# A change to a kernel

A Trainium2 kernel in raw Bass. Each change is traced through the code before it is run; then its result is given, and at the end why.

## The inputs

The reference program's inputs, by name, type and shape:

~~~text
x: float32 [16, 32, 128]
ctx_768: float32 [16, 512, 96]
L0_xattn_W_d2v: float32 [128, 96]
L0_xattn_b_d2v: float32 [128]
L0_xattn_W_img: float32 [128, 128]
L0_xattn_b_img: float32 [128]
L0_xattn_W_txt: float32 [128, 128]
L0_xattn_b_txt: float32 [128]
L0_xattn_W_att0: float32 [64, 128]
L0_xattn_b_att0: float32 [64]
L0_xattn_W_att1: float32 [64, 128]
L0_xattn_b_att1: float32 [64]
L0_xattn_W_f1: float32 [512, 256]
L0_xattn_b_f1: float32 [512]
L0_xattn_W_f2: float32 [128, 512]
L0_xattn_b_f2: float32 [128]
L0_attn_W_q: float32 [128, 128]
L0_attn_W_k: float32 [32, 128]
L0_attn_W_v: float32 [32, 128]
L0_attn_W_o: float32 [128, 128]
L0_ffn_gate_w1: float32 [128, 128]
L0_ffn_gate_b1: float32 [128]
L0_ffn_gate_w2: float32 [8, 128]
L0_ffn_gate_b2: float32 [8]
L0_ffn_W1: float32 [512, 128]
L0_ffn_b1: float32 [512]
L0_ffn_W2: float32 [128, 512]
L0_ffn_b2: float32 [128]
L0_ffn_TW1: float32 [8, 512, 128]
L0_ffn_Tb1: float32 [8, 512]
L0_ffn_TW2: float32 [8, 128, 512]
L0_ffn_Tb2: float32 [8, 128]
L1_xattn_Wq: float32 [128, 128]
L1_xattn_bq: float32 [128]
L1_xattn_Wk: float32 [96, 128]
L1_xattn_bk: float32 [128]
L1_xattn_Wv: float32 [96, 128]
L1_xattn_bv: float32 [128]
L1_xattn_Wo: float32 [128, 128]
L1_xattn_bo: float32 [128]
L1_attn_Wq: float32 [128, 128]
L1_attn_bq: float32 [128]
L1_attn_Wk: float32 [128, 128]
L1_attn_bk: float32 [128]
L1_attn_Wv: float32 [128, 128]
L1_attn_bv: float32 [128]
L1_attn_Wm: float32 [128, 128]
L1_attn_bm: float32 [128]
L1_ffn_w_freq_real: float32 [128, 128]
L1_ffn_w_freq_imag: float32 [128, 128]
L1_ffn_bias: float32 [128]
~~~

## The kernel

This version passes the check below. Parts that the changes do not touch are left out, as marked.

~~~python
import numpy as np
import concourse.bass as bass
from concourse import mybir
from contextlib import ExitStack
B, S, D = 16, 32, 128
P, DC = 512, 96
N = B * S
T = N // 128
CP = B * P
NCH = CP // 512
FF = 512
FC = FF // 128
E = 8
E1 = E + 1
H, HD = 16, 8
R = 4
LN_EPS = 1e-5
HEAD_SCALE = float(HD) ** -0.5
OFFSET = 1152.0
MAGIC = 1.5 * 2.0 ** 23 + 0x6400 + 128
ROUND = 1.5 * 2.0 ** 23
F16_TOP = 2048.0
MAX_FACTOR = 1024.0
MAX_FACTOR_PAIR = float(np.full(2, MAX_FACTOR, np.float16).view(np.float32)[0])
CLIP = 10000.0
X_COLS = {"d2v": (0, 128), "img": (128, 128), "txt": (256, 128), "att0": (384, 64),
          "att1": (448, 64), "f1": (512, 1024), "f2": (1536, 512)}
X_COUNT = [DC * D, D * D, D * D, D * 64, D * 64, 2 * D * FF, FF * D]
A_NAMES = ["q0", "k0", "v0", "o0", "gate1", "wo", "q1", "k1", "v1", "m1", "wr", "wi", "wk", "wv"]
A_COL = {n: 128 * i for i, n in enumerate(A_NAMES)}
A_WQR = 128 * len(A_NAMES)
A_G2 = A_WQR + 512
A_END = A_G2 + E
C_ID, C_COS, C_SIN = 0, 128, 192
C_HM, C_RM, C_MK0, C_MK1 = 256, 260, 264, 392
C_DC, C_DS, C_DCN, C_DSN, C_CNT = 520, 648, 776, 904, 1032
C_END = 1040
K_D2V, K_IMG, K_ATT, K_F1, K_G1, K_Z = 0, 1, 2, 3, 7, 8
K_BK, K_BV, K_BQR = 9, 10, 11
K_Q1, K_K1, K_V1 = 15, 16, 17
K_B1, K_TB1 = 18, 22
K_END = K_TB1 + FC * E
R_TXT, R_A0, R_A1, R_F2, R_BO, R_BM, R_FB, R_B2, R_G2 = (128 * i for i in range(9))
R_BQ = R_G2 + E
R_END = R_BQ + 128
Y_BANK = ((6, 7, 0), (1, 2, 3))
def perceiver(nc, x_in, ctx_in, wx_in, wa_in, w1_in, w2_in, const_in, cols_in, rows_in, factors_in, out):
    f32, bf16, f16 = mybir.dt.float32, mybir.dt.bfloat16, mybir.dt.float16
    ALU, ACT, AX = mybir.AluOpType, mybir.ActivationFunctionType, mybir.AxisListType.X
    ctx = ExitStack()
    with ctx:
        def sb(name, shape, dt=f32):
            return ctx.enter_context(nc.sbuf_tensor(name, shape, dt))
        def sem(name):
            return ctx.enter_context(nc.semaphore(name))
        cx = sb("cx", [128, CP])
        yq = sb("yq", [128, CP])
        big = sb("big", [128, 2, CP])
        w1 = sb("w1", [128, E1 * FF])
        wa = sb("wa", [128, A_END])
        sa = sb("sa", [128, 2048 + B * R * 36])
        tern = sb("tern", [128, 2048], bf16)
        cst = sb("cst", [128, C_END])
        cols = sb("cols", [128, K_END])
        rows = sb("rows", [128, R_END])
        ones = sb("ones", [128, 128])
        identh = sb("identh", [128, 128], f16)
        mparts = sb("mparts", [128, 2, R, 3], f16)
        mrest = sb("mrest", [128, 2, R])
        identb = sb("identb", [128, 128], bf16)
        maskb = sb("maskb", [128, 2, 128], bf16)
        noff = sb("noff", [128, 128], bf16)
        x = sb("x", [128, T, D])
        xn = sb("xn", [128, T, D])
        tmp = sb("tmp", [128, T, D])
        fused = sb("fused", [128, T, D])
        xT = sb("xT", [128, N])
        qTs = sb("qTs", [128, N])
        bn = sb("bn", [128, T, 6])
        mv = sb("mv", [128, T, 2])
        veps = sb("veps", [128, T])
        rstd = sb("rstd", [128, T])
        mhalf = sb("mhalf", [128, T])
        sm = sb("sm", [128, 464])
        diag = sb("diag", [128, 128])
        avg = sb("avg", [128, B])
        avgq = sb("avgq", [128, B])
        avgb = sb("avgb", [128, B], bf16)
        qb = sb("qb", [128, T, D], bf16)
        qT = sb("qT", [128, N], bf16)
        csum = sb("csum", [128, B])
        meanv = sb("meanv", [128, B])
        flags = sb("flags", [128, 2], mybir.dt.int32)
        gbc = sb("gbc", [128, E, B])
        gtok = sb("gtok", [128, T, E])
        mb1 = sb("mb1", [128, FC, B])
        mix = sb("mix", [128, 512])
        lin = sb("lin", [128, 128])
        PS = ctx.enter_context(nc.psum_tensor("PS", [128, 8, 512], f32))
        kv_off = xT[:, 0:128]
        wx = sa[:, 0:2048]
        ft = mix[:, 256:512].rearrange("p (a b) -> p a b", a=2)
        kexp = sa[:, 0:2048].rearrange("p (h n) -> p h n", h=4)
        vexp = sa[:, 2048:].rearrange("p (b r c) -> p b r c", b=B, r=R)
        zz = sa[:, 0:E * N].rearrange("p (e n) -> p e n", e=E)
        work = w1[:, FF:FF + 2048].rearrange("p (r n) -> p r n", r=4)
        wt = w1[:, FF + 2048:FF + 4096].rearrange("p (r n) -> p r n", r=4)
        xrep = w1[:, FF + 2048:FF + 4096]
        nd = w1[:, FF + 2048:FF + 3072].rearrange("p (v n) -> p v n", v=2)
        w2 = yq[:, 0:FC * E1 * D].rearrange("p (c e d) -> p c e d", c=FC, e=E1)
        u = yq[:, FC * E1 * D:FC * E1 * D + FC * N].rearrange("p (c n) -> p c n", c=FC)
        qe = yq[:, 0:4096].bitcast(f16).rearrange("p (r b n) -> p r b n", r=R, b=B)
        pt8 = yq[:, 4096:8192].rearrange("p (s n) -> p s n", s=8)
        pt4 = w1[:, FF:FF + 2048].rearrange("p (s n) -> p s n", s=4)
        tb2 = tern[:, :].bitcast(f32)
        qs16 = tern[:, :].bitcast(f16).rearrange("p (r n) -> p r n", r=R)
        y16 = yq[:, :].bitcast(f16).rearrange("p (n two) -> p n two", two=2)[:, :, 0]
        khl = yq[:, :].bitcast(f16).rearrange("p (two n) -> p two n", two=2)
        kst = big[:, :, :].rearrange("p a n -> p (a n)").bitcast(f16).rearrange("p (r n) -> p r n", r=R)
        ident = cst[:, C_ID:C_ID + 128]
        hm = cst[:, C_HM:C_HM + 4]
        rm = cst[:, C_RM:C_RM + 4]
        M_V, M_G, M_SI, M_INV = 0, 20, 30, 40
        M_ABS, M_WS, M_TH, M_NTH = 50, 58, 66, 74
        M_SC = 82
        M_NMX, M_DEN, M_RD = 96, 104, 112
        M_Z4, M_RD64 = 124, 128
        M_AL, M_BE, M_ES, M_BKS, M_BQS, M_QB = 192, 193, 194, 195, 196, 200
        M_ABC = 204
        M_MX = 208
        M_HM = 224
        M_MAG, M_WA = 250, 251
        M_SAM = 256
        M_BND = 320
        M_LO, M_HI = M_BND + 6, M_BND + 7
        M_NAN = 336
        S_BANK, ST_BANK, M_BANK, O_BANK = (0, 1, 2), (3, 4), 7, (5, 6)
        def s1(i, n=1):
            return sm[:, i:i + n]
        KEYS_AFTER_ROUND = (((2, 2), (3, 3)), ((6, 2), (7, 3), (8, 4), (9, 5)))
        KEYS_IN_FF = ((10, 4), (11, 6), (12, 0), (13, 1), (14, 2), (15, 3))
        VALUES = (tuple((c, c % 4) for c in range(8)),
                  tuple((c, 4 + (c - 8) % 3) for c in range(8, 11)),
                  tuple((c, 5 + c % 2) for c in range(11, NCH)))
        LAG_T, LAG_O, ROWS_AT = 8, 13, 2
        VALUE_STEPS = [(b, r) for b in range(3) for r in range(1, R)][:len(VALUES[2])]
        P_BANK = (4, 6)
        MIX_BANK = (6, 7, 4, 5)
        def pt(i):
            return pt8[:, i % 12, :] if i % 12 < 8 else pt4[:, i % 12 - 8, :]
        def head_queries(r, h):
            return qe[0:96, r, :, 32 * h:32 * h + 32]
        def split_queries(r):
            return qs16[0:96, r, :].rearrange("p (b q) -> p b q", q=S)
        def col(i, n=1):
            return cols[:, i:i + n]
        def row(i, n=128):
            return rows[:, i:i + n]
        def A(name, p=128):
            return wa[0:p, A_COL[name]:A_COL[name] + 128]
        def TW(name):
            c, n = X_COLS[name]
            return tern[:, c:c + n]
        names = ["ld_x", "ld_wx", "ld_wa", "ld_w1", "ld_w2", "ld_cst", "ld_cols", "ld_rows", "ld_tb2", "kst_done",
                 "out_done", "consts", "casts", "wabs", "ws_ps", "ln_veps", "ln_rstd", "ln_out", "gm_diag", "gm_ps",
                 "ternary", "txt_q", "txt_tp", "txt_qT", "txt_ps", "fk_tok", "fk_tp", "fkT",
                 "scale_ready", "f2_scale", "vp_ev", "ft_ok", "ctx_sums", "clip_step", "flag_ok", "nan_ok", "quant_dve", "quant_act", "quant_pool", "ctx_mm", "ctx_ev",
                 "kv_off_ps", "kv_mm", "kv_ev", "sc_ps", "sc_max", "sc_exp", "sc_tp", "sc_tev", "sc_teva", "pv_ps", "pv_read",
                 "f1_in", "f1_tp", "f1_qT", "f1_ps", "f1_ev", "f2_qd", "f2_qa", "f2_ps", "x_up", "x_tile", "x_done", "k_plain", "k_evp",
                 "xt_ps", "xt_ev", "xrep_ok", "qk_ps", "q_ev", "k_evd", "k_eva", "v_ps", "v_ev", "vones", "sa_ps", "sa_sub", "sa_exp",
                 "sa_tp", "sa_tevd", "sa_teva", "sa_pv", "sa_o", "ot_ps", "ot_ev", "wo_ps",
                 "g_ps", "g_relu", "g_x", "g_bc_ps", "z_ready", "u_ps", "u_pre", "u_act", "y_ps", "y_used",
                 "kp_ps", "kp_h", "kp_l", "vp_ps", "bound_in", "bound_ps", "scales_ok", "root_in", "root",
                 "lq_ps", "lq_ev", "lq_low", "lq_e", "lq_e2", "lq_e3", "key_ones", "ls_ps", "ls_max", "ls_parts", "split", "sum_step", "ls_rows_ps", "ls_rows", "lt_raw", "lt_clipped",
                 "lt_ps", "lt_exp", "lo_ps", "den_sum", "nan_marks", "nan_max",
                 "ft_ps", "lin_ps", "lin_ok", "fin_ps", "dve_link", "act_link", "pool_link"]
        s = {n: sem(n) for n in names}
        ld_ws = [sem(f"ld_ws{e}") for e in range(1, E1)]
        ld_ctx = [sem(f"ld_ctx{i}") for i in range(8)]
        block = ctx.enter_context(nc.Block())
        def chunk(c):
            return slice(512 * c, 512 * c + 512)
        def tile(t):
            return slice(128 * t, 128 * t + 128)
        @block.sync
        def _(sp):
            sp.dma_start(x[:, :, :], x_in.rearrange("(t p) d -> p t d", p=128)).then_inc(s["ld_x"], 16)
            sp.dma_start(cst[:, :], const_in).then_inc(s["ld_cst"], 16)
            sp.dma_start(wx, wx_in).then_inc(s["ld_wx"], 16)
            sp.dma_start(cols[:, :], cols_in).then_inc(s["ld_cols"], 16)
            w = CP // 8
            for i in range(8):
                sp.dma_start(cx[0:DC + 1, i * w:(i + 1) * w], ctx_in[:, i * w:(i + 1) * w]).then_inc(ld_ctx[i], 16)
            sp.dma_start(rows[:, :], rows_in[:, 0:R_END]).then_inc(s["ld_rows"], 16)
            sp.dma_start(wa[:, :], wa_in).then_inc(s["ld_wa"], 16)
            sp.dma_start(w1[:, 0:FF], w1_in[:, 0:FF]).then_inc(s["ld_w1"], 16)
            sp.wait_ge(s["f2_ps"], 1)
            sp.dma_start(tb2, rows_in[:, R_END:R_END + E * D]).then_inc(s["ld_tb2"], 16)
            sp.wait_ge(s["pv_ps"], 2 * T)
            sp.dma_start(big[96:99, :, :].rearrange("p a n -> p (a n)"), factors_in).then_inc(s["key_ones"], 16)
            sp.wait_ge(s["kp_h"], NCH)
            sp.wait_ge(s["kp_l"], NCH)
            for r in range(R):
                for part in range(3):
                    sp.dma_start(kst[32 * part:32 * part + 32, r, :],
                                 khl[32 * r:32 * r + 32, part % 2, :]).then_inc(s["kst_done"], 16)
            sp.wait_ge(s["kst_done"], 3 * R * 16)
            sp.dma_start(w2, w2_in.rearrange("p (c e d) -> p c e d", c=FC, e=E1)).then_inc(s["ld_w2"], 16)
            sp.wait_ge(s["sa_pv"], 1)
            for e in range(1, E1):
                sp.dma_start(w1[:, e * FF:(e + 1) * FF], w1_in[:, e * FF:(e + 1) * FF]).then_inc(ld_ws[e - 1], 16)
            for t in range(T):
                sp.wait_ge(s["x_done"], t + 1)
                sp.dma_start(out[128 * t:128 * t + 128, :], x[:, t, :]).then_inc(s["out_done"], 16)
            sp.wait_ge(s["out_done"], 16 * T)
        @block.gpsimd
        def _(pool):
            links = [0]
            def link(ins):
                links[0] += 1
                ins.then_inc(s["pool_link"], 1)
                pool.wait_ge(s["pool_link"], links[0])
            def rstd_of(n):
                pool.wait_ge(s["ln_veps"], n + 1)
                pool.tensor_tensor(rstd[:, :], veps[:, :], mhalf[:, :], ALU.pow).then_inc(s["ln_rstd"], 1)
            pool.memset(mhalf[:, :], -0.5)
            link(pool.memset(sm[:, :], 0.0))
            pool.memset(s1(M_MAG), MAGIC)
            pool.memset(s1(M_QB + 2), 0.5)
            pool.memset(noff[:, :], -OFFSET)
            pool.memset(ones[:, :], 1.0).then_inc(s["consts"], 1)
            rstd_of(0)
            pool.wait_ge(s["ld_cst"], 16)
            pool.tensor_copy(identb[:, :], ident)
            pool.tensor_copy(identh[:, :], ident)
            pool.tensor_copy(maskb[:, :, :], cst[:, C_MK0:C_MK0 + 256].rearrange("p (a b) -> p a b", a=2))\
                .then_inc(s["casts"], 1)
            def quantise(layer, src, pn):
                pool.wait_ge(s["scale_ready"], layer + 1)
                for c in range(1, NCH, 4):
                    pool.tensor_scalar(yq[0:pn, chunk(c)], src[0:pn, chunk(c)], sm[0:pn, M_INV + layer:M_INV + layer + 1],
                                       MAGIC, ALU.mult, ALU.add).then_inc(s["quant_pool"], 1)
            def last_keys_head(k):
                pool.wait_ge(s["k_plain"], k + 1)
                pool.tensor_scalar(kexp[:, 3, :], mix[:, :], hm[:, 3:4], 1.0, ALU.mult, ALU.mult).then_inc(s["k_evp"], 1)
            def value_ones(k):
                for b in range(B):
                    last = pool.tensor_copy(vexp[:, b, :, 32:36], rm.unsqueeze(1).broadcast_to([128, R, 4]))
                last.then_inc(s["vones"], 1)
            quantise(0, cx, DC)
            quantise(1, big[:, 0, :], 128)
            quantise(2, big[:, 0, :], 128)
            pool.wait_ge(s["root_in"], 1)
            pool.tensor_tensor(s1(M_QB + 1), s1(M_QB), s1(M_QB + 2), ALU.pow).then_inc(s["root"], 1)
            value_ones(0)
            rstd_of(1)
            last_keys_head(0)
            rstd_of(2)
            pool.wait_ge(s["u_ps"], FC)
            value_ones(1)
            rstd_of(3)
            for r in range(R):
                pool.wait_ge(s["lq_low"], r + 1)
                pool.tensor_scalar(head_queries(r, 3), split_queries(r), hm[0:96, 3:4], 1.0, ALU.mult, ALU.mult)\
                    .then_inc(s["lq_e3"], 1)
            rstd_of(4)
            last_keys_head(1)
            rstd_of(5)
        @block.scalar
        def _(act):
            links = [0]
            def link(ins):
                links[0] += 1
                ins.then_inc(s["act_link"], 1)
                act.wait_ge(s["act_link"], links[0])
            def affine(o, i, scale=1.0, bias=0.0, func=ACT.Identity, **kw):
                return nc.scalar.activation(o, i, func, bias=bias, scale=scale, **kw)
            act.wait_ge(s["ld_wx"], 16)
            act.wait_ge(s["consts"], 1)
            for n, (c, w) in enumerate(X_COLS.values()):
                last = nc.scalar.activation(big[:, 0, c:c + w], wx[:, c:c + w], ACT.Abs, accum_out=s1(M_ABS + n))
            last.then_inc(s["wabs"], 1)
            def quantise(layer, src, pn):
                act.wait_ge(s["scale_ready"], layer + 1)
                for c in range(3, NCH, 4):
                    affine(yq[0:pn, chunk(c)], src[0:pn, chunk(c)], scale=sm[0:pn, M_INV + layer:M_INV + layer + 1],
                           bias=sm[0:pn, M_MAG:M_MAG + 1]).then_inc(s["quant_act"], 1)
            def ctx_evacuate(layer, bias, with_sum=False):
                for c in range(NCH):
                    act.wait_ge(s["ctx_mm"], NCH * layer + c + 1)
                    kw = {"accum_out": avg[:, c:c + 1]} if with_sum else {}
                    affine(big[:, 0, chunk(c)], PS[:, c % 4, :], scale=s1(M_SC + layer), bias=bias, **kw)\
                        .then_inc(s["ctx_ev"], 1)
            for b in range(B):
                act.wait_ge(ld_ctx[b // 2], 16)
                last = affine(big[0:DC + 1, 1, chunk(b)], cx[0:DC + 1, chunk(b)], accum_out=csum[0:DC + 1, b:b + 1])
            last.then_inc(s["ctx_sums"], 1)
            quantise(0, cx, DC)
            act.wait_ge(s["ld_cols"], 16)
            ctx_evacuate(0, col(K_D2V))
            act.wait_ge(s["ld_wa"], 16)
            nc.scalar.activation(mix[:, 0:128], A("wk"), ACT.Abs)
            nc.scalar.activation(mix[:, 128:256].rearrange("p (r n) -> p r n", r=R),
                                 wa[:, A_WQR:A_WQR + 512].rearrange("p (r n) -> p r n", r=R)[:, :, 0:32],
                                 ACT.Square).then_inc(s["bound_in"], 1)
            act.wait_ge(s["ft_ps"], 1)
            nc.scalar.copy(ft[:, 0, :], PS[:, 4, 0:128])
            affine(ft[:, 1, :], PS[:, 4, 128:256], scale=-1.0).then_inc(s["ft_ok"], 1)
            act.wait_ge(s["txt_tp"], 1)
            nc.scalar.copy(qT[:, :], PS[:, 6, 0:256].bitcast(bf16)).then_inc(s["txt_qT"], 1)
            quantise(1, big[:, 0, :], 128)
            ctx_evacuate(1, col(K_IMG), True)
            act.wait_ge(s["lin_ps"], 1)
            nc.scalar.copy(lin[:, :], PS[:, 6, 384:512]).then_inc(s["lin_ok"], 1)
            quantise(2, big[:, 0, :], 128)
            ctx_evacuate(2, col(K_ATT))
            def key_high(c, bank):
                act.wait_ge(s["kp_ps"], c + 1)
                affine(khl[:, 0, chunk(c)], PS[:, bank, :], scale=s1(M_AL)).then_inc(s["kp_h"], 1)
            act.wait_ge(s["scales_ok"], 1)
            for j in range(2):
                act.wait_ge(s["fk_tp"], j + 1)
                affine(xT[:, :], PS[:, 7, :], scale=float(D) ** -0.5).then_inc(s["fkT"], 1)
                for t in range(T):
                    act.wait_ge(s["sc_max"], T * j + t + 1)
                    if j:
                        act.wait_ge(s["sc_tp"], t + 1)
                    nc.scalar.activation(work[:, t, :], PS[:, t, :], ACT.Exp, bias=s1(M_NMX + t),
                                         accum_out=s1(M_DEN + t)).then_inc(s["sc_exp"], 1)
                for t in range(1, T, 2):
                    act.wait_ge(s["sc_tp"], T * j + t + 1)
                    nc.scalar.copy(wt[:, t, :], PS[:, 4 + t % 2, :]).then_inc(s["sc_teva"], 1)
                    key_high(4 * j + t // 2, t // 2)
                for c, bank in KEYS_AFTER_ROUND[j]:
                    key_high(c, bank)
            act.wait_ge(s["f1_tp"], 1)
            nc.scalar.copy(qT[:, :], PS[:, 6, 0:256].bitcast(bf16)).then_inc(s["f1_qT"], 1)
            for fc in range(FC):
                act.wait_ge(s["f1_ps"], fc + 1)
                affine(work[:, fc, :], PS[:, fc, :], scale=s1(M_SC + 5), bias=col(K_F1 + fc), func=ACT.Relu)\
                    .then_inc(s["f1_ev"], 1)
            for c, bank in KEYS_IN_FF[:2]:
# ... lines 343 to 348 left out
            def context_values(part, step=None):
                for c, bank in VALUES[part] if step is None else VALUES[part][step:step + 1]:
                    act.wait_ge(s["vp_ps"], c + 1)
                    nc.scalar.copy(cx[:, chunk(c)], PS[:, bank, :]).then_inc(s["vp_ev"], 1)
            context_values(0)
            def rows_to_features(n):
                act.wait_ge(s["xt_ps"], n)
                nc.scalar.copy(xT[:, :], PS[:, 7, :]).then_inc(s["xt_ev"], 1)
# ... lines 357 to 361 left out
                def values(half):
                    act.wait_ge(s["v_ps"], 2 * k + half + 1)
                    b0 = 8 * (1 - half)
                    src = PS[:, 4 + b0 // 4:6 + b0 // 4, :].rearrange("p a (b r c) -> p (a b) r c", b=4, r=R)
                    for h in range(4):
                        affine(vexp[:, b0:b0 + 8, :, 8 * h:8 * h + 8], src[:, :, :, 8 * h:8 * h + 8],
                               scale=rm[:, h:h + 1]).then_inc(s["v_ev"], 1)
# ... lines 369 to 416 left out
        def _(dve):
            V = nc.vector
            links = [0]
            def link(ins):
                links[0] += 1
                ins.then_inc(s["dve_link"], 1)
                dve.wait_ge(s["dve_link"], links[0])
# ... lines 424 to 453 left out
            def maximum_of(i):
                n_gmax[0] += 1
                dve.wait_ge(s["gm_ps"], n_gmax[0])
                link(V.tensor_reduce(s1(M_G + i), PS[:, 7, 0:128], AX, ALU.max))
            def scales_of(i, ws):
                link(V.tensor_scalar(s1(M_SI + i), s1(M_G + i), 1e-8, 1.0 / 127.0, ALU.max, ALU.mult))
                V.tensor_tensor(s1(M_SC + i), s1(ws), s1(M_SI + i), ALU.mult)
                return V.reciprocal(s1(M_INV + i), s1(M_SI + i))
            def global_scale(i, ncols, ws, meanwhile=None):
                if ncols > 1:
                    link(V.tensor_reduce(s1(M_V + 18), s1(M_V, ncols), AX, ALU.max))
                v = s1(M_V + 18) if ncols > 1 else s1(M_V)
                V.tensor_scalar(diag[:, :], ident, v, None, ALU.mult).then_inc(s["gm_diag"], 1)
                if meanwhile is not None:
                    meanwhile()
                maximum_of(i)
                return scales_of(i, ws)
            dve.wait_ge(s["ld_x"], 16)
            dve.wait_ge(s["consts"], 1)
            layer_norm(0, xn)
            link(V.tensor_reduce(s1(M_V), xn[:, :, :].rearrange("p t d -> p (t d)"), AX, ALU.max,
                                 apply_absolute_value=True))
            dve.wait_ge(s["ld_cst"], 16)
            V.tensor_scalar(diag[:, :], ident, s1(M_V), None, ALU.mult).then_inc(s["gm_diag"], 1)
            def ctx_maxima(i0, i1):
                for i in range(i0, i1):
                    w = CP // 8
                    dve.wait_ge(ld_ctx[i], 16)
                    last = V.tensor_reduce(sm[0:DC, M_V + i:M_V + i + 1], cx[0:DC, i * w:(i + 1) * w], AX, ALU.max,
                                           apply_absolute_value=True)
                return last
            def ternary_of(which):
                for n, (c, w) in enumerate(X_COLS.values()):
                    if n in which:
                        last = V.tensor_scalar(tern[:, c:c + w], wx[:, c:c + w], s1(M_NTH + n), None, ALU.is_lt)
                link(last)
                for n, (c, w) in enumerate(X_COLS.values()):
                    if n in which:
                        V.scalar_tensor_tensor(tern[:, c:c + w], wx[:, c:c + w], s1(M_TH + n), tern[:, c:c + w],
                                               ALU.is_gt, ALU.subtract).then_inc(s["ternary"], 1)
# ... lines 494 to 498 left out
            def weight_scales():
                dve.wait_ge(s["ws_ps"], 1)
                link(V.tensor_tensor(s1(M_WS, 7), PS[:, 6, 0:7], cst[:, C_CNT:C_CNT + 7], ALU.mult))
                link(V.tensor_scalar(s1(M_WS, 7), s1(M_WS, 7), 1e-5, None, ALU.max))
                V.tensor_scalar(s1(M_TH, 7), s1(M_WS, 7), 0.5, None, ALU.mult)
                V.tensor_copy(sm[0:64, M_WA:M_WA + 1], sm[0:64, M_WS + 3:M_WS + 4])
                V.tensor_copy(sm[64:128, M_WA:M_WA + 1], sm[64:128, M_WS + 4:M_WS + 5])
                link(V.tensor_scalar(s1(M_NTH, 7), s1(M_WS, 7), -0.5, None, ALU.mult))
                ternary_of((0,))
            for layer in range(3):
                src, pn = (cx, DC) if layer == 0 else (big[:, 0, :], 128)
                if layer:
                    for c in range(NCH):
                        dve.wait_ge(s["ctx_ev"], NCH * (layer - 1) + c + 1)
                        last = V.tensor_reduce(s1(M_V + c), big[:, 0, chunk(c)], AX, ALU.max, apply_absolute_value=True)
                    link(last)
                last = global_scale(layer, 8 if layer == 0 else NCH, (M_WS, M_WS + 1, M_WA)[layer],
                                    weight_scales if layer == 0 else None)
                last.then_inc(s["scale_ready"], 1)
                dve.wait_ge(s["scale_ready"], layer + 1)
                for c in range(0, NCH, 2):
                    V.tensor_scalar(yq[0:pn, chunk(c)], src[0:pn, chunk(c)], sm[0:pn, M_INV + layer:M_INV + layer + 1],
                                    MAGIC, ALU.mult, ALU.add).then_inc(s["quant_dve"], 1)
# ... lines 522 to 526 left out
                elif layer == 1:
# ... lines 528 to 530 left out
                    dve.wait_ge(s["txt_ps"], 1)
                    dve.wait_ge(s["ld_rows"], 16)
                    V.scalar_tensor_tensor(fused[:, :, :], PS[:, 5, :].rearrange("p (t d) -> p t d", t=T), s1(M_SC + 3),
                                           row(R_TXT).unsqueeze(1).broadcast_to([128, T, D]), ALU.mult, ALU.add)
            def bound_step(n):
                if n == 0:
# ... lines 537 to 561 left out
            dve.wait_ge(s["lin_ok"], 1)
            dve.wait_ge(s["ld_cols"], 16)
            for c in range(NCH):
                dve.wait_ge(s["kv_mm"], c + 1)
                V.tensor_tensor(big[:, 1, chunk(c)].rearrange("p (k n) -> p k n", k=4),
                                PS[:, 4 + c % 2, :].rearrange("p (k n) -> p k n", k=4),
                                kv_off.unsqueeze(1).broadcast_to([128, 4, 128]), ALU.add).then_inc(s["kv_ev"], 1)
                if c % 2:
                    bound_step(c // 2)
            def key_low(c, bank):
                dve.wait_ge(s["kp_h"], c + 1)
                V.scalar_tensor_tensor(khl[:, 1, chunk(c)], PS[:, bank, :], s1(M_AL), khl[:, 0, chunk(c)],
                                       ALU.mult, ALU.subtract).then_inc(s["kp_l"], 1)
            for j in range(2):
# ... lines 576 to 587 left out
                dve.wait_ge(s["fk_tok"], j + 1)
                V.scalar_tensor_tensor(fused[:, :, :], row(R_A0 + 128 * j).unsqueeze(1).broadcast_to([128, T, D]), 0.1,
                                       fused[:, :, :], ALU.mult, ALU.add)
                for t in range(0, T, 2):
# ... lines 592 to 612 left out
            for c, bank in ((5, 1),) + KEYS_AFTER_ROUND[1]:
                key_low(c, bank)
            V.tensor_tensor(x[:, :, :], x[:, :, :], row(R_F2).unsqueeze(1).broadcast_to([128, T, D]), ALU.add)
            for fc in range(FC):
                dve.wait_ge(s["f1_ev"], fc + 1)
# ... lines 618 to 632 left out
            pair = xn[:, :, :].rearrange("p t (n two) -> p t n two", two=2)
            cos = cst[:, C_COS:C_COS + 64].unsqueeze(1).broadcast_to([128, T, 64])
            sin = cst[:, C_SIN:C_SIN + 64].unsqueeze(1).broadcast_to([128, T, 64])
            V.tensor_tensor(fused[:, :, 0:64], pair[:, :, :, 0], cos, ALU.mult)
            V.tensor_tensor(tmp[:, :, 0:64], pair[:, :, :, 1], sin, ALU.mult)
# ... lines 638 to 641 left out
            def self_attention(k):
                dve.wait_ge(s["xt_ev"], (1, 4)[k])
                V.tensor_copy(xrep.rearrange("p (b h q) -> p b h q", b=B, h=4),
                              xT[:, :].rearrange("p (b q) -> p b q", q=S).unsqueeze(2).broadcast_to([128, B, 4, S]))\
                    .then_inc(s["xrep_ok"], 1)
                dve.wait_ge(s["qk_ps"], 2 * k + 2)
# ... lines 648 to 652 left out
                for r in range(R):
# ... lines 654 to 657 left out
                    V.tensor_tensor(work[:, r, :].rearrange("p (g n) -> p g n", n=S), sc,
                                    mx.unsqueeze(2).broadcast_to([128, 16, S]), ALU.subtract).then_inc(s["sa_sub"], 1)
                for r in (0, 2):
                    dve.wait_ge(s["sa_tp"], R * k + r + 1)
# ... lines 662 to 667 left out
                for a in range(2):
                    rd = s1(M_RD64 + 32 * a, 32).rearrange("p (g h) -> p g h", h=4).unsqueeze(3)\
                        .broadcast_to([128, 8, 4, HD])
                    last = V.tensor_tensor(tmp[:, 2 * a:2 * a + 2, :].rearrange("p t (r h d) -> p (t r) h d", r=R, h=4),
                                           pv[a][:, :, 0:32].rearrange("p g (h d) -> p g h d", h=4), rd, ALU.mult)
                last.then_inc(s["sa_o"], 1)
            def add_bias(r):
                link(V.tensor_tensor(x[:, :, :], x[:, :, :], row(r).unsqueeze(1).broadcast_to([128, T, D]), ALU.add))
            self_attention(0)
            layer_norm(2, xn, s["ln_out"], (s["wo_ps"], 0))
            dve.wait_ge(s["g_relu"], 1)
            link(V.tensor_reduce(s1(M_HM, 16), fused[:, :, :].rearrange("p t (b q) -> p (t b) q", q=S), AX, ALU.add))
            V.tensor_tensor(mix[:, 0:128].rearrange("p (e b) -> p e b", e=E),
                            wa[:, A_G2:A_G2 + E].unsqueeze(2).broadcast_to([128, E, B]),
                            s1(M_HM, 16).unsqueeze(1).broadcast_to([128, E, B]), ALU.mult).then_inc(s["g_x"], 1)
            dve.wait_ge(s["g_bc_ps"], 1)
            link(V.scalar_tensor_tensor(gbc[:, :, :], PS[:, 1, 0:128].rearrange("p (e b) -> p e b", e=E), 1.0 / S,
                                        row(R_G2, E).unsqueeze(2).broadcast_to([128, E, B]), ALU.mult, ALU.add))
            for e in range(E):
                V.tensor_tensor(zz[:, e, :].rearrange("p (b q) -> p b q", q=S), xT[:, :].rearrange("p (b q) -> p b q", q=S),
                                gbc[:, e, :].unsqueeze(2).broadcast_to([128, B, S]), ALU.mult).then_inc(s["z_ready"], 1)
            be = "p (c b e) -> p c b e"
            link(V.tensor_tensor(mix[:, :].rearrange(be, c=FC, b=B),
                                 gbc[:, :, :].rearrange("p e b -> p b e").unsqueeze(1).broadcast_to([128, FC, B, E]),
                                 col(K_TB1, FC * E).rearrange("p (c e) -> p c e", c=FC).unsqueeze(2)
                                 .broadcast_to([128, FC, B, E]), ALU.mult))
            link(V.tensor_reduce(mb1[:, :, :], mix[:, :].rearrange(be, c=FC, b=B), AX, ALU.add))
            link(V.tensor_tensor(mb1[:, :, :], mb1[:, :, :], col(K_B1, FC).unsqueeze(2).broadcast_to([128, FC, B]), ALU.add))
            te = "p (t e b) -> p t e b"
            link(V.tensor_tensor(mix[:, 0:128].rearrange(te, t=T, e=E),
                                 gbc[:, :, :].rearrange("p e (t b) -> p t e b", t=T),
                                 rm.unsqueeze(1).unsqueeze(1).broadcast_to([128, T, E, 4]), ALU.mult))
            link(V.tensor_reduce(gtok[:, :, :], mix[:, 0:128].rearrange(te, t=T, e=E), AX, ALU.add))
            add_bias(R_B2)
            dve.wait_ge(s["ld_tb2"], 16)
            for e in range(E):
                for t in range(T):
# ... lines 705 to 707 left out
                if e % 2:
                    fc = e // 2
                    dve.wait_ge(s["u_ps"], fc + 1)
                    V.tensor_tensor(u[:, fc, :].rearrange("p (b q) -> p b q", q=S),
                                    PS[:, 2 + fc, :].rearrange("p (b q) -> p b q", q=S),
                                    mb1[:, fc, :].unsqueeze(2).broadcast_to([128, B, S]), ALU.add).then_inc(s["u_pre"], 1)
            for t in range(T):
                for g in range(3):
# ... lines 716 to 740 left out
            def clip(i):
                sc = PS[:, S_BANK[i % 3], :]
                V.tensor_copy(mix[:, :], sc).then_inc(s["clip_step"], 1)
                dve.wait_ge(s["clip_step"], 3 * i + 1)
                V.tensor_tensor(mix[:, :], mix[:, :], mix[:, :], ALU.not_equal).then_inc(s["clip_step"], 1)
                dve.wait_ge(s["clip_step"], 3 * i + 2)
                V.tensor_reduce(s1(M_NAN + 64 + i), mix[:, :], AX, ALU.max)
                V.tensor_scalar(sc, sc, s1(M_LO), s1(M_HI), ALU.max, ALU.min).then_inc(s["clip_step"], 1)
                dve.wait_ge(s["clip_step"], 3 * i + 3)
            def clip_transposed(i):
                dve.wait_ge(s["lt_raw"], i + 1)
                sc = PS[:, ST_BANK[i % 2], :]
                V.tensor_scalar(sc, sc, s1(M_LO), s1(M_HI), ALU.max, ALU.min).then_inc(s["lt_clipped"], 1)
# ... lines 754 to 784 left out
            def sum_denominators(g):
                dve.wait_ge(s["lo_ps"], 2 * g + 2)
                V.tensor_reduce(s1(M_NAN + g), PS[:, O_BANK[g % 2], 256:512], AX, ALU.add).then_inc(s["den_sum"], 1)
# ... lines 788 to 833 left out
            for t in range(T):
                V.copy_predicated(qTs[:, tile(t)].rearrange("p (b q) -> p b q", q=S),
                                  flags[:, 1:2].unsqueeze(2).broadcast_to([128, 4, S]),
                                  meanv[:, 4 * t:4 * t + 4].unsqueeze(2).broadcast_to([128, 4, S]))\
                    .then_inc(s["nan_ok"], 1)
            layer_norm(4, xn, s["ln_out"], (s["wo_ps"], 1))
# ... lines 840 to 849 left out
        def _(pe):
            def mm(o, lhsT, rhs, start=True, stop=True, **kw):
                return nc.tensor.matmul(o, lhsT, rhs, start=start, stop=stop, **kw)
            n_gmax = [0]
            def spread_max():
                n_gmax[0] += 1
                pe.wait_ge(s["gm_diag"], n_gmax[0])
                mm(PS[:, 7, 0:128], ones[:, :], diag[:, :]).then_inc(s["gm_ps"], 1)
            def transpose_rows(bank, src, idm, f=None):
                for t in range(T):
                    o = PS[:, bank, tile(t)] if f is None else PS[:, bank, 0:256].bitcast(bf16)[:, tile(t)]
                    last = nc.tensor.transpose(o, src[:, t, :], idm)
                return last
# ... lines 863 to 866 left out
            def quantised(layer, c):
                if c % 2 == 0:
                    pe.wait_ge(s["quant_dve"], 8 * layer + c // 2 + 1)
                elif c % 4 == 1:
                    pe.wait_ge(s["quant_pool"], 4 * layer + c // 4 + 1)
                else:
                    pe.wait_ge(s["quant_act"], 4 * layer + c // 4 + 1)
            cosm, sinm = cst[:, C_DC:C_DC + 128], cst[:, C_DS:C_DS + 128]
            cosn, nsinn = cst[:, C_DCN:C_DCN + 128], cst[:, C_DSN:C_DSN + 128]
            att = tern[:, 384:512]
            noff4 = noff[:, :].unsqueeze(1).broadcast_to([128, 4, 128])
            for layer in range(3):
                w = (TW("d2v")[0:DC, :], TW("img"), att)[layer]
                pn = DC if layer == 0 else 128
                if layer == 1:
                    pe.wait_ge(s["ld_wa"], 16)
                    mm(PS[:, 4, 0:128], A("wr"), cosm, stop=False)
                    mm(PS[:, 4, 0:128], A("wi"), sinm, start=False)
# ... lines 885 to 905 left out
                pe.wait_ge(s["ternary"], 5 if layer else 1)
                for c in range(NCH):
                    quantised(layer, c)
                    if NCH * layer + c >= 4:
                        pe.wait_ge(s["ctx_ev"], NCH * layer + c - 3)
                    mm(PS[:, c % 4, :], w, y16[0:pn, chunk(c)], stop=False)
                    mm(PS[:, c % 4, :], w, noff4[0:pn], start=False).then_inc(s["ctx_mm"], 1)
# ... lines 913 to 919 left out
            def keys(c, bank):
                mm(PS[:, bank, :], wk, cx[0:DC + 1, chunk(c)]).then_inc(s["kp_ps"], 1)
            for j in range(2):
                pe.wait_ge(s["fk_tok"], j + 1)
                transpose_rows(7, tmp, ident).then_inc(s["fk_tp"], 1)
                pe.wait_ge(s["fkT"], j + 1)
                pe.wait_ge(s["ctx_ev"], 3 * NCH)
                pe.wait_ge(s["kv_ev"], NCH)
                for t in range(T):
                    if j:
                        pe.wait_ge(s["kp_l"], t + 1)
                    for b in range(4):
                        c = 128 * t + 32 * b
                        last = mm(PS[32 * b:32 * b + 32, t, :], xT[:, c:c + 32], big[:, 0, chunk(4 * t + b)])
                    last.then_inc(s["sc_ps"], 1)
                def transposed(t):
                    pe.wait_ge(s["sc_exp"], T * j + t + 1)
                    if t >= 2:
                        if t % 2:
                            pe.wait_ge(s["sc_teva"], 2 * j + 1)
                        else:
                            pe.wait_ge(s["sc_tev"], 2 * j + 1)
                    for k in range(4):
                        last = nc.tensor.transpose(PS[:, 4 + t % 2, tile(k)], work[:, t, tile(k)], ident)
                    last.then_inc(s["sc_tp"], 1)
                def mixed(t):
# ... lines 946 to 949 left out
                    for k in range(4):
                        for b in range(4):
                            c = 512 * (4 * t + b) + 128 * k + 64 * j
                            last = mm(PS[32 * b:32 * b + 32, MIX_BANK[t], 0:128],
                                      wt[:, t, 128 * k + 32 * b:128 * k + 32 * b + 32],
                                      big[:, 1, c:c + 64].unsqueeze(1).broadcast_to([128, 2, 64]),
                                      start=(k == 0), stop=(k == 3))
                    last.then_inc(s["pv_ps"], 1)
# ... lines 958 to 976 left out
            pe.wait_ge(s["ternary"], 7)
            avg_rows = avgb[:, :].unsqueeze(2).broadcast_to([128, B, S])
            for fc in range(FC):
                pe.wait_ge(s["kp_l"], 6 if fc < 2 else 5 + fc)
# ... lines 981 to 999 left out
            def context_values(part, step=None):
                for n, (c, bank) in enumerate(VALUES[part] if step is None else VALUES[part][step:step + 1]):
                    n += step or 0
                    if part == 0 and c < 4:
                        pe.wait_ge(s["kp_l"], 13 + c)
                    elif n >= (4, 3, 2)[part]:
                        pe.wait_ge(s["vp_ev"], c - (3, 2, 1)[part])
                    for k in range(4):
                        a = 512 * c + 128 * k
                        last = mm(PS[:, bank, tile(k)], cx[0:DC + 1, a:a + 128], wv)
                    last.then_inc(s["vp_ps"], 1)
            context_values(0)
            def rows_to_features(n, src):
                for t in range(T):
                    pe.wait_ge(s["ln_out"], T * (n - 1) + t + 1)
                    last = nc.tensor.transpose(PS[:, 7, tile(t)], src[:, t, :], ident)
                last.then_inc(s["xt_ps"], 1)
            def self_attention(k):
# ... lines 1018 to 1021 left out
                def values(half):
                    for b in range(8 * (1 - half), 8 * (2 - half)):
                        last = mm(PS[:, 4 + b // 4, tile(b % 4)],
                                  xrep[:, tile(b)], A(v))
                    last.then_inc(s["v_ps"], 1)
# ... lines 1027 to 1030 left out
                for r in range(R):
                    mm(PS[:, r, :], identb[:, :], maskb[:, k, :].unsqueeze(1).broadcast_to([128, 4, 128]), stop=False,
                       skip_group_check=True)
                pe.wait_ge(s["q_ev"], k + 1)
# ... lines 1035 to 1075 left out
            def hidden(fc, e):
                return mm(PS[:, 2 + fc, :], w1[:, FF * e + 128 * fc:FF * e + 128 * fc + 128],
                          zz[:, e - 1, :] if e else xT[:, :], start=(e == 0), stop=(e == E))
            pe.wait_ge(s["ld_w1"], 16)
            pe.wait_ge(s["vp_ev"], len(VALUES[0]) + len(VALUES[1]))
            hidden(0, 0)
# ... lines 1082 to 1086 left out
            for fc in range(FC):
# ... lines 1088 to 1092 left out
                last.then_inc(s["u_ps"], 1)
            pe.wait_ge(s["ld_w2"], 16)
            for t in range(T):
                if t >= 2:
# ... lines 1097 to 1110 left out
            def scores(i):
                b, r = i // R, i % R
                if i >= 3:
                    pe.wait_ge(s["ls_max"], i - 2)
                if b == 0:
                    pe.wait_ge(s["lq_ev"], r + 1)
                    pe.wait_ge(s["lq_e"], 2 * r + 2)
                    pe.wait_ge(s["lq_e2"], r + 1)
                    pe.wait_ge(s["lq_e3"], r + 1)
                mm(PS[:, S_BANK[i % 3], :], qe[0:96, r, b, :], kst[0:96, r, chunk(b)]).then_inc(s["ls_ps"], 1)
            def maxima_rows(b):
                pe.wait_ge(s["ls_parts"], b + 1)
                if b >= 1:
                    pe.wait_ge(s["ls_rows"], b)
                for r in range(R):
                    last = mm(PS[96:99, M_BANK, tile(r)], mparts[:, b % 2, r, :], identh[:, :])
                last.then_inc(s["ls_rows_ps"], 1)
# ... lines 1128 to 1132 left out
                def products(p0, p1, start):
                    for k in range(4):
                        last = mm(PS[:, ST_BANK[i % 2], tile(k)], kst[p0:p1, r, 512 * b + 128 * k:512 * b + 128 * k + 128],
                                  qe[p0:p1, r, b, :], start=start and k == 0, skip_group_check=True)
                    return last
                with pe.If(in_bounds == 0):
                    products(0, 96, True).then_inc(s["lt_raw"], 1)
                    pe.wait_ge(s["lt_clipped"], i + 1)
                    products(96, 99, False).then_inc(s["lt_ps"], 1)
                with pe.If(in_bounds != 0):
                    products(0, 99, True).then_inc(s["lt_ps"], 1)
            def outputs(b, k):
                if b % 2 == 0 and b >= 4 and k == 0:
                    pe.wait_ge(s["sum_step"], 6 * (b // 2 - 2) + 4)
                    pe.wait_ge(s["den_sum"], b // 2 - 1)
                if b == 0 and k == 0:
                    pe.wait_ge(s["vp_ev"], NCH)
                if k == 0:
                    pe.wait_ge(s["lt_exp"], R * b + R)
                bank = O_BANK[(b // 2) % 2]
                first = b % 2 == 0 and k == 0
                for r in range(R):
                    v0 = 512 * b + 128 * k + 32 * r
                    mm(PS[32 * r:32 * r + 32, bank, tile(b % 2)], cx[:, v0:v0 + 32],
                       pt(R * b + r)[:, tile(k)], start=first, stop=False, skip_group_check=True)
                for r in range(R):
                    last = mm(PS[32 * r:32 * r + 32, bank, tile(2 + b % 2)], ones[:, 0:32],
                              pt(R * b + r)[:, tile(k)], start=False, stop=(b % 2 == 1 and k == 3),
                              skip_group_check=True)
                if k == 3:
                    last.then_inc(s["lo_ps"], 1)
            pe.wait_ge(s["kst_done"], 3 * R * 16)
            pe.wait_ge(s["key_ones"], 16)
            for n in range(R * B + LAG_O):
                b, r = n // R, n % R
                if n < R * B:
                    scores(n)
                if 0 <= n - LAG_T < R * B:
                    transposed_scores(n - LAG_T)
                if (b, r) in VALUE_STEPS:
                    context_values(2, VALUE_STEPS.index((b, r)))
                if n >= LAG_O:
                    outputs((n - LAG_O) // 4, (n - LAG_O) % 4)
                if r == ROWS_AT and 1 <= b <= B:
                    maxima_rows(b - 1)
            spread_max()
            for t in range(T):
                pe.wait_ge(s["nan_ok"], t + 1)
                mm(PS[:, t, 0:128], qTs[:, tile(t)], A("wo")).then_inc(s["wo_ps"], 1)
            rows_to_features(4, xn)
            self_attention(1)
            rows_to_features(5, xn)
            pe.wait_ge(s["xt_ev"], 5)
            for t in range(T):
                mm(PS[:, t, 0:128], xT[:, tile(t)], lin[:, :]).then_inc(s["fin_ps"], 1)
def _constants():
    c = np.zeros((128, C_END), np.float32)
    p = np.arange(128)
    c[:, C_ID:C_ID + 128] = np.eye(128)
    theta = (1.0 / 10000.0 ** (np.arange(64, dtype=np.float32) / 64)).astype(np.float32)
    ang = (p % S).astype(np.float32)[:, None] * theta[None, :]
    c[:, C_COS:C_COS + 64] = np.cos(ang)
    c[:, C_SIN:C_SIN + 64] = np.sin(ang)
    c[:, C_HM:C_HM + 4] = ((p // HD) % 4)[:, None] == np.arange(4)[None, :]
    c[:, C_RM:C_RM + 4] = (p // 32)[:, None] == np.arange(4)[None, :]
    later = (p % S)[None, :] > (p % S)[:, None]
    c[:, C_MK0:C_MK0 + 128] = later * -1e9
    c[:, C_MK1:C_MK1 + 128] = later * -1e12
    a = 2 * np.pi * ((p[:, None] * p[None, :]) % D) / D
    c[:, C_DC:C_DC + 128], c[:, C_DS:C_DS + 128] = np.cos(a), np.sin(a)
    c[:, C_DCN:C_DCN + 128], c[:, C_DSN:C_DSN + 128] = np.cos(a) / D, -np.sin(a) / D
    c[:, C_CNT:C_CNT + 7] = 1.0 / np.array(X_COUNT)
    return c
def _pad(a, rows=128):
    z = np.zeros((rows, a.shape[1]), np.float32)
    z[:a.shape[0]] = a
    return z
def kernel(**inputs):
    import concourse.bacc as _bacc
    from concourse import mybir as _mybir
    from concourse.bass_utils import run_bass_kernel_spmd as _run
    v = {k: np.asarray(a) for k, a in inputs.items()}
    X, SA0, F0 = "L0_xattn_", "L0_attn_", "L0_ffn_"
    X1, SA1, F1 = "L1_xattn_", "L1_attn_", "L1_ffn_"
    def rep_heads(w):
        return np.repeat(w.reshape(R, 1, HD, D), 4, axis=1).reshape(D, D).T
    wx = np.concatenate([_pad(v[X + "W_d2v"].T), v[X + "W_img"].T, v[X + "W_txt"].T, v[X + "W_att0"].T,
                         v[X + "W_att1"].T, v[X + "W_f1"].T[:128], v[X + "W_f1"].T[128:]]
                        + [v[X + "W_f2"].T[128 * c:128 * c + 128] for c in range(FC)], axis=1)
    wqr = np.tile(v[X1 + "Wq"].reshape(D, R, 1, 32), (1, 1, 4, 1)).reshape(D, 512)
    wa = np.concatenate(
        [v[SA0 + "W_q"].T, rep_heads(v[SA0 + "W_k"]), rep_heads(v[SA0 + "W_v"]), v[SA0 + "W_o"].T,
         v[F0 + "gate_w1"].T, v[X1 + "Wo"], v[SA1 + "Wq"], v[SA1 + "Wk"], v[SA1 + "Wv"], v[SA1 + "Wm"],
         v[F1 + "w_freq_real"], v[F1 + "w_freq_imag"],
         _pad(np.concatenate([v[X1 + "Wk"], v[X1 + "bk"][None]])), _pad(np.concatenate([v[X1 + "Wv"], v[X1 + "bv"][None]])),
         wqr, v[F0 + "gate_w2"].T], axis=1)
    w1 = np.concatenate([v[F0 + "W1"][None], v[F0 + "TW1"]]).transpose(2, 0, 1).reshape(D, E1 * FF)
    w2 = np.concatenate([v[F0 + "W2"][None], v[F0 + "TW2"]])
    w2 = w2.reshape(E1, D, FC, 128).transpose(3, 2, 0, 1).reshape(128, FC * E1 * D)
    tb1 = v[F0 + "Tb1"].reshape(E, FC, 128).transpose(2, 1, 0).reshape(128, FC * E)
    c1 = lambda a: a.reshape(-1, 128).T
    cols = np.concatenate([c1(v[X + "b_d2v"]), c1(v[X + "b_img"]),
                           c1(np.concatenate([v[X + "b_att0"], v[X + "b_att1"]])), c1(v[X + "b_f1"]),
                           c1(v[F0 + "gate_b1"]), np.zeros((128, 3), np.float32),
                           c1(np.tile(v[X1 + "bq"].reshape(R, 1, 32), (1, 4, 1)).reshape(512)),
                           c1(v[SA1 + "bq"]), c1(v[SA1 + "bk"]), c1(v[SA1 + "bv"]), c1(v[F0 + "b1"]), tb1], axis=1)
    assert cols.shape[1] == K_END
    a0, a1 = v[X + "b_att0"], v[X + "b_att1"]
    row = np.concatenate([v[X + "b_txt"], a0, a0, a1, a1, v[X + "b_f2"], v[X1 + "bo"], v[SA1 + "bm"], v[F1 + "bias"],
                          v[F0 + "b2"], v[F0 + "gate_b2"], v[X1 + "bq"], v[F0 + "Tb2"].reshape(-1)])
    assert row.shape[0] == R_END + E * D
    arrays = {
        "x_in": v["x"].reshape(N, D), "ctx_in": np.concatenate([v["ctx_768"].reshape(CP, DC).T, np.ones((1, CP), np.float32)]), "wx_in": wx, "wa_in": wa,
        "w1_in": w1, "w2_in": w2, "const_in": _constants(), "cols_in": cols, "rows_in": np.tile(row[None], (128, 1)),
        "factors_in": np.full((3, 2 * CP), MAX_FACTOR_PAIR, np.float32),
    }
    arrays = {k: np.ascontiguousarray(a) for k, a in arrays.items()}
    nc = _bacc.Bacc("TRN2", target_bir_lowering=False, num_devices=1)
    args = [nc.dram_tensor(k, a.shape, _mybir.dt.float32, kind="ExternalInput").ap() for k, a in arrays.items()]
    args.append(nc.dram_tensor("out", (N, D), _mybir.dt.float32, kind="ExternalOutput").ap())
    perceiver(nc, *args)
    return _run(nc, [arrays], core_ids=[0]).results[0]["out"].reshape(B, S, D)
~~~

## The check

Each version is built for the chip and then run in the instruction-level simulator with its race detector on. The run must end, and the outputs must be finite and agree with the reference within bounds. A version can fail by a data race, a semaphore race, a deadlock, NaN or inf, wrong values, a read of memory that it has not written, or a refusal by the build. The simulator fills memory that was never written with NaN and refuses most reads of bytes that still belong to an earlier tile.

## Change 1, to the kernel above

~~~diff
--- before.py
+++ after.py
@@ -44,7 +44,7 @@
 R_BQ = R_G2 + E
 R_END = R_BQ + 128
 Y_BANK = ((6, 7, 0), (1, 2, 3))
-def perceiver(nc, x_in, ctx_in, wx_in, wa_in, w1_in, w2_in, const_in, cols_in, rows_in, factors_in, out):
+def perceiver(nc, x_in, ctx_in, wx_in, wa_in, w1_in, w2_in, const_in, cols_in, rows_in, out):
     f32, bf16, f16 = mybir.dt.float32, mybir.dt.bfloat16, mybir.dt.float16
     ALU, ACT, AX = mybir.AluOpType, mybir.ActivationFunctionType, mybir.AxisListType.X
     ctx = ExitStack()
@@ -82,6 +82,7 @@
         rstd = sb("rstd", [128, T])
         mhalf = sb("mhalf", [128, T])
         sm = sb("sm", [128, 464])
+        factors = sb("factors", [128, 128])
         diag = sb("diag", [128, 128])
         avg = sb("avg", [128, B])
         avgq = sb("avgq", [128, B])
@@ -161,7 +162,7 @@
         def TW(name):
             c, n = X_COLS[name]
             return tern[:, c:c + n]
-        names = ["ld_x", "ld_wx", "ld_wa", "ld_w1", "ld_w2", "ld_cst", "ld_cols", "ld_rows", "ld_tb2", "kst_done",
+        names = ["ld_x", "factors", "ld_wx", "ld_wa", "ld_w1", "ld_w2", "ld_cst", "ld_cols", "ld_rows", "ld_tb2", "kst_done",
                  "out_done", "consts", "casts", "wabs", "ws_ps", "ln_veps", "ln_rstd", "ln_out", "gm_diag", "gm_ps",
                  "ternary", "txt_q", "txt_tp", "txt_qT", "txt_ps", "fk_tok", "fk_tp", "fkT",
                  "scale_ready", "f2_scale", "vp_ev", "ft_ok", "ctx_sums", "clip_step", "flag_ok", "nan_ok", "quant_dve", "quant_act", "quant_pool", "ctx_mm", "ctx_ev",
@@ -197,7 +198,9 @@
             sp.wait_ge(s["f2_ps"], 1)
             sp.dma_start(tb2, rows_in[:, R_END:R_END + E * D]).then_inc(s["ld_tb2"], 16)
             sp.wait_ge(s["pv_ps"], 2 * T)
-            sp.dma_start(big[96:99, :, :].rearrange("p a n -> p (a n)"), factors_in).then_inc(s["key_ones"], 16)
+            sp.wait_ge(s["factors"], 1)
+            sp.dma_start(big[96:99, :, :].rearrange("p a (k n) -> p (a k) n", n=128),
+                         factors[96:99, :].unsqueeze(1).broadcast_to([3, 8 * NCH, 128])).then_inc(s["key_ones"], 16)
             sp.wait_ge(s["kp_h"], NCH)
             sp.wait_ge(s["kp_l"], NCH)
             for r in range(R):
@@ -229,6 +232,7 @@
             pool.memset(s1(M_QB + 2), 0.5)
             pool.memset(noff[:, :], -OFFSET)
             pool.memset(ones[:, :], 1.0).then_inc(s["consts"], 1)
+            pool.memset(factors[96:99, :], MAX_FACTOR_PAIR).then_inc(s["factors"], 1)
             rstd_of(0)
             pool.wait_ge(s["ld_cst"], 16)
             pool.tensor_copy(identb[:, :], ident)
@@ -1244,7 +1248,6 @@
     arrays = {
         "x_in": v["x"].reshape(N, D), "ctx_in": np.concatenate([v["ctx_768"].reshape(CP, DC).T, np.ones((1, CP), np.float32)]), "wx_in": wx, "wa_in": wa,
         "w1_in": w1, "w2_in": w2, "const_in": _constants(), "cols_in": cols, "rows_in": np.tile(row[None], (128, 1)),
-        "factors_in": np.full((3, 2 * CP), MAX_FACTOR_PAIR, np.float32),
     }
     arrays = {k: np.ascontiguousarray(a) for k, a in arrays.items()}
     nc = _bacc.Bacc("TRN2", target_bir_lowering=False, num_devices=1)
~~~

### Trace

1. Hunks in order.
- Signature: `factors_in` is dropped.
- New SBUF tensor `factors`, [128, 128] fp32.
- New semaphore `factors`.
- SP queue: the DRAM load into `big[96:99]` becomes a wait on `factors` and an SBUF-to-SBUF DMA from `factors[96:99, :]`, broadcast; it still adds 16 to `key_ones`.
- Pool queue: memset of `factors[96:99, :]` to `MAX_FACTOR_PAIR`, adding 1 to `factors`.
- Host: the `factors_in` array is dropped.

2. Arguments. `arrays` now holds nine entries from `x_in` to `rows_in`; with `out` that is ten, matching the ten parameters after `nc`.

3. SBUF space, bytes per partition. Does the extra 512 fit?
- cx 32768, yq 32768, big 65536, w1 4608×4 = 18432: 149504.
- wa: A_WQR 1792, A_G2 2304, A_END 2312, so 9248. sa: (2048+2304)×4 = 17408. tern 4096. cst 4160. Running: 184416.
- cols: K_END 54, 216. rows: R_G2 1024, R_BQ 1032, R_END 1160, 4640. ones 512, identh 256, mparts 48, mrest 32, identb 256, maskb 512, noff 256: 6728. Running: 191144.
- x, xn, tmp, fused, xT, qTs: 6×2048 = 12288. Running: 203432.
- bn 96, mv 32, veps, rstd, mhalf 16 each, sm 1856, diag 512, avg 64, avgq 64, avgb 32, qb 1024, qT 1024, csum 64, meanv 64, flags 8, gbc 512, gtok 128, mb1 256, mix 2048, lin 512: 8344. Running: 211776.
- With `factors`: 212288.
The Trainium skill, "SBUF — State Buffer", gives about 208 KiB usable after the descriptor scratch. That leaves about 500. Rounding every tensor up to 32 bytes adds 8 (cols), 16 (mparts), 48 (veps, rstd, mhalf) and 24 (flags): 96. Rounding to 64 adds about 450. Either fits; the margin is thin.

4. Semaphore count. About 116 names plus 8 `ld_ws` and 8 `ld_ctx`, near 132. `factors` gets one increment, from the memset itself, and one wait for 1, so only that increment meets it.

5. Deadlock? Pool's memset stands after `pool.memset(ones...)` and before `rstd_of(0)`; the only wait ahead of it is Pool's own `link`. It fires early, long before SP passes `pv_ps >= 8`. No cycle.

6. The memset's neighbours. Before it: writes to `sm`, `noff`, `ones`; after it: `rstd_of(0)` reads `veps`, `mhalf`, writes `rstd`. None touches `factors`. `consts` remains attached to the `ones` memset. The operand is SBUF, starts at partition 96 (a quadrant start), three partitions, all within Q7 core 6's range 96 to 111. It is the first printed Pool instruction on a partition subrange; the range comes from dim 0, as required.

7. Value. 1024.0 in fp16 is 0x6400, so the pair is 0x64006400, a normal fp32 near 9.5e21. It is exactly representable, so the fp32 memset stores that pattern, and the DMA is fp32 to fp32 with no cast. Viewed through `kst` as f16, each half reads 1024.0, the same bytes the host array delivered.

8. Shapes. `big[96:99]` is [3, 2, 8192]; `k` = 8192/128 = 64, `(a k)` = 128; a's step 8192 equals 64×128, so the merge is regular. Destination [3, 128, 128]. Source: [3, 8×NCH, 128] with NCH = 16, also [3, 128, 128]. Coverage: k=0 writes 0..127, k=64 writes 8192..8319, k=127 writes 16256..16383. All 16384 words per partition, each named once.

9. DMA legality. The Trainium skill, "DMA: Bandwidth & Descriptors", says a source may repeat as a broadcast while a destination must name each element once. Partitions come from dim 0 on both sides; the later steps are 0 and 1 on the source, 128 and 1 on the destination, inside the row. Runs are 512 contiguous bytes; 3 engines get about 128 descriptors each, far below 65,535. The read covers only partitions 96 to 98, columns 0 to 127, exactly what the memset wrote, after `sp.wait_ge(s["factors"], 1)`.

10. Destination ordering. `sp.wait_ge(s["pv_ps"], 2 * T)` still precedes the DMA, covering the `mixed` matmuls on `big[:, 1]`; the bytes written and the place in the queue are unchanged. The `kst` DMAs write partitions 0 to 95 only, disjoint. TensorE's `pe.wait_ge(s["key_ones"], 16)` precedes `products`, and this DMA is the only printed increment of `key_ones`. Other writers of partitions 96 to 98 may lie in left-out lines, not judged here.

11. Weighing. No race, uninitialised read or cycle appears in the printed lines. The riskiest new access is the broadcast DMA's read of `factors[96:99]`, closed by `sp.wait_ge(s["factors"], 1)`. The remaining risk is a build refusal over space, with about 500 bytes spare, or over the step-0 source. The version should pass.

Verdict before the run: it passes the check (chance of passing: 82 in 100).

### Result

The version failed with a data race.

~~~text
RaceCondition: Serialization hazard (Pool instruction with Q7 core 6 writing SBUF partitions 96-111 then Pool instruction with Q7 core 0 writing SBUF partitions 96-111): the earlier instruction is Pool instruction #10 and engine Pool is only synchronized with Pool instructions through #6 when the current instruction issues; two Q7 cores both reading, or both writing, the same 16 SBUF partitions at the same time can corrupt data and hang the Pool engine (seen on trn2 hardware). Make the Pool engine wait for the earlier instruction's completion before it issues the current one.
Earlier instruction:
I-114 :  PL Memset out=[dt.float32@ones_set:[[128, 128], [1, 128]]] mode=Const constant=1065353216  update:S[consts]++1
Current instruction:
I-115 :  PL Memset out=[dt.float32@factors_set+12288:[[128, 3], [1, 128]]] mode=Const constant=1677747200  update:S[factors]++1
~~~

## Trying a fix

The message sets Pool instruction #10, `pool.memset(ones[:, :], 1.0)`, whose core 6 writes partitions 96-111, against the current memset of `factors[96:99, :]`, done there by core 0. Cores are counted from the operand's start partition, so a start at 96 moves that block to core 0; step 6 named core 6. Pool has waited only through #6, its `link`, and nothing waits for `ones`. The added memset set it off. The next instruction, the `pow` of `rstd_of(0)`, has the same slip: core 6 writes there, and `ln_veps` does not follow `factors`. A repair needs Pool waits before and after, or a start at partition 0. The tensor already has 128 partitions, so filling all of it keeps the block with core 6. The other printed Pool operands start at partition 0.

~~~diff
--- before.py
+++ after.py
@@ -233,5 +233,5 @@
             pool.memset(noff[:, :], -OFFSET)
             pool.memset(ones[:, :], 1.0).then_inc(s["consts"], 1)
-            pool.memset(factors[96:99, :], MAX_FACTOR_PAIR).then_inc(s["factors"], 1)
+            pool.memset(factors[:, :], MAX_FACTOR_PAIR).then_inc(s["factors"], 1)
             rstd_of(0)
             pool.wait_ge(s["ld_cst"], 16)
~~~

With its start at partition 0, the memset gives each core the same 16 partitions as its neighbours, which closes both the reported pair and the one with `rstd_of(0)`. No space, semaphore or wait is added, and the DMA still reads only `factors[96:99, :]` after the increment. What remains is that the broadcast DMA has not yet been reached in a run; its shapes, coverage and ordering look sound, so a pass is likely. Chance of passing: 92 in 100.

The patched version passed the check.

The run confirms that the reported hazard is gone and that the broadcast DMA works in the simulator; the patched version was not run on a chip. The patch cures the fault without a new wait, and gives up only the three-partition memset. "Nothing waits for `ones`" is too wide: `act.wait_ge(s["consts"], 1)` and `dve.wait_ge(s["consts"], 1)` do; Pool does not before its `factors` memset. "A repair needs Pool waits before and after, or a start at partition 0" is too narrow as well: a memset on another engine, such as VectorE, would also keep the Q7 cores apart.

## Why change 1 failed

Two Q7 cores may not both read, or both write, the same 16 partitions at once, even in different tensors; the message states this. The Trainium skill, "GPSIMD Engine Reference", adds that consecutive Pool instructions do not hold the cores together. Before the change the unlinked memsets all started at partition 0, so each group kept its core. The message reports corruption and hangs on trn2; no run on a chip is shown.

The trace in hindsight. Step 6 went wrong. "None touches `factors`" is true but does not clear the neighbours, and "all within Q7 core 6's range 96 to 111" names the wrong core. The step assumed that neighbours conflict only through shared bytes, and that a core's range does not depend on where the operand starts; both are wrong. It noticed the partition subrange but missed the real novelty, a start at a partition other than 0.

Step 5 had recorded that `link` is the only earlier wait, which was the fact needed, but used it only to rule out a deadlock. Step 11's "No race, uninitialised read or cycle appears in the printed lines" was therefore false, since both memsets are printed, and so is the unordered `pow` of `rstd_of(0)` behind them. It named the DMA read as riskiest; that read passed unchanged in the patched version.

Step 4 miscounted: there are 135 names, 151 semaphores with `ld_ws` and `ld_ctx`. Step 3's 212288 bytes recount correctly, and no second fault showed.

To carry over. When a change makes Pool compute operands start at different partitions, work out which Q7 core serves each group of 16 partitions in every Pool instruction that no completion wait separates from the changed one, before it and after it, whatever tensors they touch. If different cores both read, or both write, the same group, the later instruction needs a wait that follows the earlier one's completion, or an explicit drain before it, unless the clash itself is removed by giving the operands the same start partition or moving one instruction to another engine.
